# A change to a kernel

A Trainium2 kernel in raw Bass. Each change is traced through the code before it is run; then its result is given, and at the end why.

## The inputs

From the reference program:

~~~python
kernel_name = 'mk_conv_seq_d2_conv_nhwc512_r4_3c9ce2'
~~~

The reference program's inputs, by name, type and shape:

~~~text
x: float32 [4, 32, 32, 128]
L0_conv_attn_mask: float32 [16, 64, 64]
L0_conv_norm1_g: float32 [128]
L0_conv_norm1_b: float32 [128]
L0_conv_qkv_w: float32 [384, 128]
L0_conv_qkv_b: float32 [384]
L0_conv_proj_w: float32 [128, 128]
L0_conv_proj_b: float32 [128]
L0_conv_norm2_g: float32 [128]
L0_conv_norm2_b: float32 [128]
L0_conv_fc1_w: float32 [1024, 128]
L0_conv_fc1_b: float32 [1024]
L0_conv_fc2_w: float32 [128, 512]
L0_conv_fc2_b: float32 [128]
L1_conv_Wq: float32 [128, 16]
L1_conv_bq: float32 [16]
L1_conv_Wk: float32 [128, 16]
L1_conv_bk: float32 [16]
L1_conv_Wv: float32 [128, 128]
L1_conv_bv: float32 [128]
L1_conv_gamma: float32 [1]
~~~

## The kernel

This version passes the check below. Parts that the changes do not touch are left out, as marked.

~~~python
from contextlib import ExitStack
import concourse.bass as bass
import numpy as np
from concourse import mybir
F32 = mybir.dt.float32
F16 = mybir.dt.float16
BF16 = mybir.dt.bfloat16
ALU = mybir.AluOpType
ACT = mybir.ActivationFunctionType
AX = mybir.AxisListType
B, H, W, DIM = 4, 32, 32, 128
WIN, SHIFT = 8, 4
HEADS, HD = 16, 8
NWIN = (H // WIN) * (W // WIN)
WTOK = WIN * WIN
PAIRS = NWIN * B // 2
TOK = B * H * W
CHUNK = 512
CHUNKS = TOK // CHUNK
TPC = CHUNK // 128
HIDDEN = 4 * DIM
HBLK = HIDDEN // 128
CQK = DIM // 8
NB = H * W
BT = NB // 128
# ... lines 26 to 31 stand in the diff
def at(start, size):
    return bass.ds(start, size)
def build(nc, t):
    ctx = ExitStack()
    with ctx:
        def sb(name, shape, dt=F32):
            return ctx.enter_context(nc.sbuf_tensor(name, shape, dt))
        def sem(name):
            return ctx.enter_context(nc.semaphore(name))
        qkv_w = sb("qkv_w", [128, 3 * DIM])
        qkv_b = sb("qkv_b", [33, 3 * DIM])
        g1b1 = sb("g1b1", [128, 4])
        w_scaled = sb("w_scaled", [128, 2 * HIDDEN])
        qkv_w16 = sb("qkv_w16", [128, 2, 3 * DIM], F16)
        qkv_b16 = sb("qkv_b16", [33, 3 * DIM], F16)
        sel33 = sb("sel33", [33, 128], F16)
        rope = sb("rope", [128, 2, 2, HD])
        ident = sb("ident", [128, 128])
        ident16 = sb("ident16", [128, 128], F16)
        identb = sb("identb", [128, 128], BF16)
        proj_w = sb("proj_w", [64, 2, DIM])
        proj_b = sb("proj_b", [128, DIM])
        fc1_w = sb("fc1_w", [128, 2 * HIDDEN])
        fc1_w16 = sb("fc1_w16", [128, 2, 2 * HIDDEN], F16)
        fc1_b = sb("fc1_b", [128, 2 * HBLK])
        fc1_bias = sb("fc1_bias", [128, 2 * HBLK])
        fc2_w = sb("fc2_w", [128, HBLK, DIM])
        fc2_ws = sb("fc2_ws", [128, HBLK, DIM])
        cols = sb("cols", [128, 4])
        fg_w = sb("fg_w", [128, 2, 64])
        fg_b = sb("fg_b", [64, 4])
        wv = sb("wv", [128, DIM])
        ln_const = sb("ln_const", [128, 3, TPC])
        ones = sb("ones", [128, 128])
# ... lines 66 to 69 left out
        x_all = sb("x_all", [128, PAIRS, DIM])
        a_all = sb("a_all", [128, PAIRS, 2, HP, HD])
        until_mlp = ExitStack()
        xn_all = until_mlp.enter_context(nc.sbuf_tensor("xn_all", [128, PAIRS, 2, 128], F16))
        v_hi = until_mlp.enter_context(nc.sbuf_tensor("v_hi", [128, 2, HP, 2, 2, HD + 1], F16))
        v_lo = until_mlp.enter_context(nc.sbuf_tensor("v_lo", [128, 2, HP, 2, 2, HD + 1], F16))
        ps = ctx.enter_context(nc.psum_tensor("ps", [128, 8, 512], F32))
        loaded = sem("loaded")
        x_loaded = [sem(f"x_loaded{c}") for c in range(CHUNKS)]
# ... lines 79 to 114 left out
        def wait(eng, s, value):
            if not isinstance(value, int) or value > 0:
                eng.wait_ge(s, value)
        N_LOADS = 20
        with ExitStack() as st:
            def tmp(name, shape, dt=F32):
                return st.enter_context(nc.sbuf_tensor(name, shape, dt))
# ... lines 122 to 131 left out
            with nc.Block() as block:
                @block.sync
                def _(sp):
                    for c in range(CHUNKS):
                        sp.dma_start(x_all[:, TPC * c:TPC * c + TPC, :],
                                     t["x"][:, TPC * c:TPC * c + TPC, :]).then_inc(x_loaded[c], 16)
                        if c == 0:
                            for dst, name in ((qkv_w, "qkv_w"), (qkv_b, "qkv_b"), (g1b1, "g1b1"), (ident16, "ident16"),
                                              (ident, "ident"), (sel33, "sel33")):
                                sp.dma_start(dst[:], t[name]).then_inc(loaded, 16)
                    for dst, name in ((rope, "rope"), (mask_f, "mask"), (identb, "identb"), (proj_w, "proj_w"),
# ... lines 143 to 145 left out
                        sp.dma_start(dst[:], t[name]).then_inc(loaded, 16)
                @block.vector
                def _(dve):
# ... lines 149 to 157 left out
                    def ready(c):
                        dve.wait_ge(ln_turned, c + 1)
                        dve.tensor_copy(xn_all[:, TPC * c:TPC * c + TPC].rearrange("p t s q -> p (t s q)"),
                                        ps[:, c % 2, :].bitcast(F16)).then_inc(ln_ready, 1)
# ... lines 162 to 181 left out
                    dve.tensor_copy(qkv_w16[:, 0, :], w_scaled[:, 0:3 * DIM]).then_inc(prep_dve, 1)
# ... lines 183 to 205 left out
                    dve.tensor_tensor(fc1_bias[:], ps[:, 3, 0:2 * HBLK], fc1_b[:], ALU.add).then_inc(prep_dve, 1)
# ... lines 207 to 209 left out
                    dve.tensor_scalar(fc2_ws[:], fc2_w[:], 1.0 / WSCALE, None, ALU.mult).then_inc(prep_dve, 1)
# ... lines 211 to 213 left out
                    dve.tensor_tensor(mrest[:], m, mask16[:, 0], ALU.subtract).then_inc(prep_dve, 1)
# ... lines 215 to 217 left out
                    dve.tensor_tensor(mask16[:, 2], mrest[:], mask16[:, 1], ALU.subtract).then_inc(prep_dve, 1)
# ... lines 219 to 252 left out
                def _(act):
                    for c in range(CHUNKS):
# ... lines 255 to 258 left out
                        act.activation(xh[:, c % 2, :], xn[:, c % 2, :], ACT.Copy).then_inc(ln_hi, 1)
# ... lines 260 to 277 left out
        with ExitStack() as st:
            def tmp(name, shape, dt=F32):
                return st.enter_context(nc.sbuf_tensor(name, shape, dt))
# ... lines 281 to 288 left out
            mx = tmp("mx", [128, 2, HEADS])
# ... lines 290 to 302 left out
            def steps(eng, body):
                for n in range(FIRST, LOOP_FROM):
                    body(n, n // 2, n % 2)
                with eng.Fori(LOOP_FROM // 2, LOOP_TO // 2) as it:
                    for u in range(2):
                        body(it * 2 + u, it, u)
                for n in range(LOOP_TO, LAST + 1):
                    body(n, n // 2, n % 2)
            def valid(n, lag):
                return not isinstance(n, int) or 0 <= n - lag < PAIRS
            def turned_keys(copy, u, groups):
                for j in groups:
                    rows = slice(ROWS * j, ROWS * j + ROWS)
                    last = copy(k_t[rows, u, j], t1_ps[rows, 1])
                return last
            with nc.Block() as block:
                @block.tensor
                def _(pe):
                    pe.wait_ge(ln_ready, CHUNKS)
# ... lines 322 to 324 left out
                    def project(out, i, cols):
# ... lines 326 to 328 left out
                        return pe.matmul(out, sel33[:], qkv_b16[:, cols], start=False, stop=True,
                                         skip_group_check=True)
# ... lines 331 to 347 left out
                    def body(n, it, u, parts):
# ... lines 349 to 395 left out
                def _(dve):
# ... lines 397 to 401 left out
                    def body(n, it, u):
# ... lines 403 to 411 left out
                        if valid(n, 0):
# ... lines 413 to 418 left out
                            dve.tensor_scalar(hi, mx[:, u, :], -1.0 / MSCALE, None, ALU.mult).then_inc(mhi_done, 1)
                            dve.wait_ge(mhi_done, n + 1)
                            dve.scalar_tensor_tensor(out=lo, in0=mx[:, u, :], scalar=-1.0 / MSCALE, in1=hi,
                                                     op0=ALU.mult, op1=ALU.subtract).then_inc(mlo_done, 1)
                        if valid(n, 2):
                            dve.wait_ge(vhi_done, n - 1)
                            for e in range(2):
                                rows = slice(64 * e, 64 * e + 64)
# ... lines 427 to 434 left out
                        if valid(n, 3):
                            i = n - 3
                            dve.wait_ge(pv_done, n - 2)
                            for r in range(2):
                                rows = slice(64 * r, 64 * r + 64)
# ... lines 440 to 442 left out
                            for r in range(2):
                                rows = slice(64 * r, 64 * r + 64)
# ... lines 445 to 451 left out
                def _(act):
# ... lines 453 to 456 left out
                    def body(n, it, u):
                        v = 1 - u
                        if valid(n, 1):
                            act.wait_ge(st_done, n)
                            wait(act, plo_done, n - 2)
                            act.activation(e_buf[:, v], ps[:, ST_BANK:ST_BANK + 2, :].rearrange("p b (h q) -> p (b h) q", h=8),
                                           ACT.Exp).then_inc(exp_done, 1)
                        if valid(n, -1):
                            act.wait_ge(qt_ready, n + 2)
                            turned_keys(copy, v, (2, 3)).then_inc(ka_ready, 1)
                        if valid(n, 0):
                            act.wait_ge(t2_done, n + 1)
                            copy(q_t2[:, u], t2_ps).then_inc(q2_ready, 1)
                        if valid(n, 1):
                            act.wait_ge(v_done, n)
                            wait(act, pv_done, n - 2)
                            for e in range(2):
                                rows = slice(64 * e, 64 * e + 64)
                                last = copy(v_hi[rows, v, :, e, :, 0:HD],
                                            v_ps[rows, :].rearrange("p (h r d) -> p h r d", r=2, d=HD))
                            last.then_inc(vhi_done, 1)
                        if valid(n, -2):
                            act.wait_ge(r_done, n + 3)
                            copy(q_rows[:, u, :, 0:16].rearrange("p h (r d) -> p h r d", r=2),
                                 rot[:, u, 0].unsqueeze(2).broadcast_to([128, HEADS, 2, HD]))
                            copy(k_rows[:, u].rearrange("p h (r d) -> p h r d", d=HD)[:, :, 0:3:2, :],
                                 rot[:, u, 1].unsqueeze(2).broadcast_to([128, HEADS, 2, HD])).then_inc(hi_done, 1)
                        if valid(n, 1):
                            act.wait_ge(exp_done, n)
                            wait(act, pv_done, n - 2)
                            copy(p_hi[:, v], e_buf[:, v]).then_inc(phi_done, 1)
                    steps(act, body)
                @block.gpsimd
                def _(pool):
                    pool.wait_ge(rows_set, 4)
                    def body(n, it, u):
                        v = 1 - u
                        if valid(n, -1):
                            pool.wait_ge(hi_done, n + 2)
                            pool.tensor_tensor(q_rows[:, v, :, 16:24], rot[:, v, 0], q_rows[:, v, :, 0:8], ALU.subtract)
                            pool.memset(q_rows[:, v, :, MAXROW:MAXROW + 2], 0.0)
                            pool.tensor_tensor(k_rows[:, v, :, 8:16], rot[:, v, 1], k_rows[:, v, :, 0:8], ALU.subtract)\
                                .then_inc(lo_done, 1)
                        if valid(n, -2):
                            pool.wait_ge(rope_done, n + 3)
                            wait(pool, hi_done, n + 1)
                            pool.tensor_tensor(
                                rot[:, u].rearrange("p a h (s d) -> p (a h) s d", s=2),
                                ta[:, u].rearrange("p a h (s d) -> p (a h) s d", s=2),
                                tb[:, u].rearrange("p a h (s d) -> p (a h) s d", s=2)[:, :, ::-1, :], ALU.add)\
                                .then_inc(r_done, 1)
                        if valid(n, 2):
                            pool.wait_ge(phi_done, n - 1)
                            pool.tensor_tensor(p_lo[:, u], e_buf[:, u], p_hi[:, u], ALU.subtract).then_inc(plo_done, 1)
                    steps(pool, body)
        until_mlp.close()
        x2_all = sb("x2_all", [128, B, NWIN, WTOK])
# ... lines 514 to 534 left out
        x2_done = sem("x2_done")
        with ExitStack() as st:
            def tmp(name, shape, dt=F32):
                return st.enter_context(nc.sbuf_tensor(name, shape, dt))
# ... lines 539 to 555 left out
            def steps(eng, body):
                body(0, 0, True, False)
                body(1, 1, True, True)
                with eng.Fori(1, CHUNKS // 2) as it:
                    for u in range(2):
                        body(it * 2 + u, u, True, True)
                body(CHUNKS, 0, False, True)
            with nc.Block() as block:
                @block.gpsimd
                def _(pool):
                    pool.wait_ge(norm_done, PAIRS)
                    def body(c, u, front, back):
                        if not front:
                            return
                        wait(pool, a_turned, c - 1)
                        pool.tensor_copy(a_s[:, u].rearrange("p t e d -> p (t e d)"),
                                         a_all[:, at(c * TPC, TPC)].rearrange("p t e h d -> p (t e h d)"))\
                            .then_inc(a_ready, 1)
                        wait(pool, x1_ready, c - 1)
                        pool.tensor_tensor(xb[:, u], x_all[:, at(c * TPC, TPC)],
                                           proj_b[:].unsqueeze(1).broadcast_to([128, TPC, DIM]), ALU.add).then_inc(xb_ready, 1)
                        pool.wait_ge(l2_stats, c * 2 + 2)
                        wait(pool, l2_norm, c - 1)
                        pool.tensor_tensor(veps[:, u, :], mv[:, u, :, 1], ln_const[:, 1, :], ALU.add).then_inc(l2_pool, 1)
                        pool.tensor_tensor(nmean[:, u, :], mv[:, u, :, 0], ln_const[:, 2, :], ALU.mult).then_inc(l2_pool, 1)
                        pool.wait_ge(l2_pool, c * 3 + 2)
                        pool.tensor_tensor(rstd[:, u, :], veps[:, u, :], ln_const[:, 0, :], ALU.pow).then_inc(l2_pool, 1)
                        pool.wait_ge(l2_pool, c * 3 + 3)
                        pool.tensor_tensor(nmr[:, u, :], nmean[:, u, :], rstd[:, u, :], ALU.mult).then_inc(l2_rstd, 1)
                        pool.wait_ge(l2_hi, c + 1)
                        wait(pool, l2_turned, c - 1)
                        pool.tensor_tensor(yl[:, u, :], yn[:, u, :], yh[:, u, :], ALU.subtract).then_inc(l2_lo, 1)
                    steps(pool, body)
                @block.tensor
                def _(pe):
                    pe.wait_ge(norm_done, PAIRS)
                    def fc1(c, u, k, bank, done):
# ... lines 593 to 595 left out
                        last.then_inc(done, 1)
                    def fc2(c, k):
                        pe.wait_ge(h_done, c * HBLK + k + 1)
                        pe.matmul(ps[:, 7, :], fc2_ws[:, k, :], hid[:, k % 2, :], start=(k == 0), stop=False,
                                  skip_group_check=True).then_inc(h_used, 1)
                    def body(c, u, front, back):
                        if front:
                            pe.wait_ge(a_ready, c + 1)
                            wait(pe, at_act, c)
                            wait(pe, at_dve, c)
                            for k in range(2 * TPC):
                                last = pe.matmul(ps[0:64, k // 4, 128 * (k % 4):128 * (k % 4) + 128],
                                                 a_s[:, u, k // 2, k % 2, :], ident[:], start=(k % 4 == 0), stop=True,
                                                 skip_group_check=True)
                            last.then_inc(a_turned, 1)
                        if back:
                            b = c - 1
                            v = 1 - u
                            for k in range(HBLK):
                                if k == 0:
                                    pe.wait_ge(l2_ready, b + 1)
                                wait(pe, silu_done, b * HBLK + (k - 1) if not isinstance(b, int) or b * HBLK + k > 1 else 0)
                                fc1(b, v, HBLK + k, 3 + 2 * (k % 2), gate_done)
                                wait(pe, h_done, b * HBLK + (k - 1) if not isinstance(b, int) or b * HBLK + k > 1 else 0)
                                fc1(b, v, k, 4 + 2 * (k % 2), up_done)
                                if k == 1:
                                    wait(pe, x2_done, b)
                                if k >= 1:
                                    fc2(b, k - 1)
                        if front:
                            pe.wait_ge(at_act, c + 1)
                            pe.wait_ge(at_dve, c + 1)
                            wait(pe, l2_ready, c)
                            for k in range(TPC):
                                for r in range(2):
                                    last = pe.matmul(ps[:, 2, 128 * k:128 * k + 128],
                                                     a_t[:, u, r, 2 * k:2 * k + 2, :],
                                                     proj_w[:, r, :], start=(k == 0 and r == 0), stop=(r == 1),
                                                     skip_group_check=True)
# ... lines 635 to 652 left out
                def _(dve):
                    def body(c, u, front, back):
                        if front:
                            dve.wait_ge(a_turned, c + 1)
                            wait(dve, prj_done, c - 1)
                            dve.tensor_copy(a_t[:, u, :, 0:TPC, :], ps[0:64, 0, :].rearrange("p (k r q) -> p r k q", r=2, q=64))\
                                .then_inc(at_dve, 1)
                        if back:
                            b = c - 1
                            for k in range(HBLK):
                                dve.wait_ge(up_done, b * HBLK + k + 1)
                                dve.wait_ge(silu_done, b * HBLK + k + 1)
                                if k >= 2 or not isinstance(b, int) or b > 0:
                                    dve.wait_ge(h_used, b * HBLK + k - 1)
                                dve.scalar_tensor_tensor(out=hid[:, k % 2, :], in0=ps[:, 4 + 2 * (k % 2), :],
                                                         scalar=fc1_bias[:, k:k + 1], in1=sg[:, k % 2, :], op0=ALU.add,
                                                         op1=ALU.mult).then_inc(h_done, 1)
                        if front:
                            dve.wait_ge(prj_done, c + 1)
                            dve.wait_ge(xb_ready, c + 1)
                            wait(dve, mlp_done, c - 1)
                            dve.tensor_tensor(x1[:, u].rearrange("p t q -> p (t q)"), ps[:, 2, :],
                                              xb[:, u].rearrange("p t q -> p (t q)"), ALU.add).then_inc(x1_ready, 1)
                            dve.wait_ge(x1_ready, c + 1)
                            wait(dve, l2_rstd, c - 1)
# ... lines 678 to 686 left out
                            wait(dve, l2_lo, c - 1)
                            for k in range(TPC):
                                last = dve.tensor_scalar(yn[:, u, 128 * k:128 * k + 128], x1[:, u, k, :],
                                                         rstd[:, u, k:k + 1], nmr[:, u, k:k + 1], ALU.mult, ALU.add)
                            last.then_inc(l2_norm, 1)
                            dve.wait_ge(l2_turned, c + 1)
                            dve.tensor_copy(y_t[:, u].rearrange("p s q -> p (s q)"), ps[:, 2, :].bitcast(F16))\
                                .then_inc(l2_ready, 1)
                    steps(dve, body)
                @block.scalar
                def _(act):
                    def body(c, u, front, back):
                        if front:
                            act.wait_ge(a_turned, c + 1)
                            wait(act, prj_done, c - 1)
                            act.activation(a_t[:, u, :, TPC:2 * TPC, :],
                                           ps[0:64, 1, :].rearrange("p (k r q) -> p r k q", r=2, q=64), ACT.Copy).then_inc(at_act, 1)
                        if back:
                            b = c - 1
                            for k in range(HBLK):
                                act.wait_ge(gate_done, b * HBLK + k + 1)
                                if k >= 2 or not isinstance(b, int) or b > 0:
                                    act.wait_ge(h_done, b * HBLK + k - 1)
                                act.activation(sg[:, k % 2, :], ps[:, 3 + 2 * (k % 2), :], ACT.Silu,
                                               bias=fc1_bias[:, HBLK + k:HBLK + k + 1], scale=1.0 / WSCALE)\
                                    .then_inc(silu_done, 1)
                        if front:
                            act.wait_ge(l2_norm, c + 1)
                            wait(act, l2_turned, c - 1)
                            act.activation(yh[:, u, :], yn[:, u, :], ACT.Copy).then_inc(l2_hi, 1)
                        if back:
                            b = c - 1
                            act.wait_ge(mlp_done, b + 1)
                            act.activation(x2_all[:, :, at(b * 2, 2), :],
                                           ps[:, 7, :].rearrange("p (w b q) -> p b w q", w=2, b=B),
# ... lines 722 to 909 stand in the diff
    pos = np.arange(WIN, dtype=np.float32)
    ang = pos[:, None] * inv
    rows = np.broadcast_to(ang[:, None, :], (WIN, WIN, d1)).reshape(WTOK, d1)
    cols = np.broadcast_to(ang[None, :, :], (WIN, WIN, d1)).reshape(WTOK, d1)
    a = np.concatenate([rows, cols], 1).astype(np.float32)
    cos, sin = np.cos(a), np.sin(a)
    c = np.concatenate([cos, cos], 1)
    s = np.concatenate([sin, -sin], 1)
    table = np.stack([c, s]) / WSCALE
    both = np.stack([table * HD ** -0.5, table], 2)
    both = np.concatenate([both, both], 1)
    return np.ascontiguousarray(both.transpose(1, 0, 2, 3)).astype(np.float32)
def kernel(**inputs):
    import concourse.bacc as bacc
    from concourse.bass_utils import run_bass_kernel_spmd
    def a(name):
        return np.asarray(inputs[name])
    def L0(name):
        return a("L0_conv_" + name)
    def L1(name):
        return a("L1_conv_" + name)
    x = np.roll(a("x"), (-SHIFT, -SHIFT), (1, 2))
    nh, nw = H // WIN, W // WIN
    x = x.reshape(B, nh, WIN, nw, WIN, DIM).transpose(1, 3, 0, 2, 4, 5).reshape(PAIRS, 2 * WTOK, DIM)
    ch = np.arange(DIM).reshape(HP, 2, HD).transpose(1, 0, 2).reshape(DIM)
    qkv_w, qkv_b = L0("qkv_w"), L0("qkv_b")
    proj = L0("proj_w")[:, ch].T.reshape(2, 64, DIM).transpose(1, 0, 2)
    mask = L0("attn_mask")
    both = np.stack([mask.transpose(1, 0, 2), mask.transpose(2, 0, 1)], 1)
    fc1_b = L0("fc1_b").reshape(2 * HBLK, 128).T
    zero = np.zeros(DIM, np.float32)
# ... lines 941 to 944 left out
    data = {
        "x": x.transpose(1, 0, 2),
        "qkv_w": qkv_w.T,
        "qkv_b": np.broadcast_to(qkv_b, (33, 3 * DIM)),
        "g1b1": np.stack([L0("norm1_g"), L0("norm1_b"), L0("norm2_g"), L0("norm2_b")], 1),
        "ident16": np.eye(128, dtype=np.float16),
        "ident": np.eye(128, dtype=np.float32),
# ... lines 952 to 956 left out
        "proj_b": np.broadcast_to(L0("proj_b"), (128, DIM)),
        "fc1_w": L0("fc1_w").T,
        "fc1_b": fc1_b,
        "fc2_w": L0("fc2_w").T.reshape(HBLK, 128, DIM).transpose(1, 0, 2),
        "cols": np.stack([L0("fc2_b"), np.broadcast_to(L1("gamma"), (DIM,)), L1("bv"), zero], 1),
        "fg_w": np.stack([np.tile(L1("Wq"), (1, 4)), np.tile(L1("Wk"), (1, 4))], 1),
        "fg_b": np.stack([np.tile(L1("bq"), 4), np.tile(L1("bk"), 4), lo_f, lo_g], 1),
        "wv": L1("Wv"),
        "ln_const": np.broadcast_to(np.array([-0.5, EPS, -1], np.float32)[:, None], (128, 3, TPC)),
# ... lines 966 to 978 left out
~~~

## The check

Each version is built for the chip and then run in the instruction-level simulator with its race detector on. The run must end, and the outputs must be finite and agree with the reference within bounds. A version can fail by a data race, a semaphore race, a deadlock, NaN or inf, wrong values, a read of memory that it has not written, or a refusal by the build. The simulator fills memory that was never written with NaN and refuses most reads of bytes that still belong to an earlier tile.

## Change 1, to the kernel above

~~~diff
--- before.py
+++ after.py
@@ -26,6 +26,7 @@
 EPS = 1e-5
 WSCALE = 64.0
 MSCALE = 256.0
+RSCALE = 1024.0
 ROWS = 32
 HP = HEADS // 2
 MAXROW = 3 * HD
@@ -722,188 +723,252 @@
                                            ACT.Identity, bias=cols[:, 0:1], scale=1.0).then_inc(x2_done, 1)
                     steps(act, body)
         xs_ready = sem("xs_ready")
+        xg_done = sem("xg_done")
         fg_done = sem("fg_done")
-        fg_f32 = sem("fg_f32")
         fg_hi = sem("fg_hi")
         fg_ready = sem("fg_ready")
         v4_done = sem("v4_done")
-        v_ready = sem("v_ready")
+        v4_ready = sem("v4_ready")
         s4_done = sem("s4_done")
         max4_done = sem("max4_done")
+        mh_tmp = sem("mh_tmp")
+        mh_ready = sem("mh_ready")
         mt_done = sem("mt_done")
-        mrow_tmp = sem("mrow_tmp")
         mrow_ready = sem("mrow_ready")
         st4_done = sem("st4_done")
         exp4_done = sem("exp4_done")
         sum_done = sem("sum_done")
         pv4_done = sem("pv4_done")
         den_done = sem("den_done")
-        rden_done = sem("rden_done")
-        scaled_done = sem("scaled_done")
+        o_raw_ready = sem("o_raw_ready")
+        rec4_done = sem("rec4_done")
+        r_turned = sem("r_turned")
+        div_done = sem("div_done")
         o_ready = sem("o_ready")
         stored = [sem(f"stored{u}") for u in range(2)]
         pads_set = sem("pads_set")
-        KR = 97
+        SUMS = BT - 1
+        E_BUFS = 4
         with ExitStack() as st:
             def tmp(name, shape, dt=F32):
                 return st.enter_context(nc.sbuf_tensor(name, shape, dt))
-            xs = tmp("xs", [128, NB])
+            xs = tmp("xs", [128, 2, NB])
+            xg = tmp("xg", [128, 2, NB])
+            gbv = tmp("gbv", [128, 1])
             fg = tmp("fg", [64, 2, NB])
             fgh = tmp("fgh", [64, 2, NB], F16)
-            f_rows = tmp("f_rows", [128, NB], F16)
-            g_rows = tmp("g_rows", [128, NB], F16)
-            val = tmp("val", [128, BT, DIM])
+            f_rows = tmp("f_rows", [128, 2, NB], F16)
+            g_rows = tmp("g_rows", [128, 2, NB], F16)
+            val = tmp("val", [128, 2, BT, DIM])
             mx = tmp("mx4", [128, BT])
-            mtmp = tmp("mtmp", [128, NB], F16)
-            e4 = tmp("e4", [128, 3, NB])
+            mh = tmp("mh", [128, BT, 64], F16)
+            e4 = tmp("e4", [128, E_BUFS, NB])
             acc = tmp("acc", [128, 2, NB])
-            rden = tmp("rden", [128, NB])
-            o4 = tmp("o4", [128, NB])
+            o_raw = tmp("o_raw", [128, NB])
+            gamma_s = tmp("gamma_s", [128, 1])
+            rec4 = tmp("rec4", [128, BT])
+            rh = tmp("rh", [128, 2, BT], F16)
+            o4 = tmp("o4", [128, 2, 512])
             ob = tmp("ob", [128, 2, NB])
-            def batches(eng, body):
-                with eng.Fori(0, B // 2) as it:
+            S4, ST4, PV4, AUX = 0, 2, 4, 6
+            def two(bank, rows=slice(0, 128)):
+                return ps[rows, bank:bank + 2, :].rearrange("p a b -> p (a b)")
+            def steps(eng, body):
+                body(-1, -1, 1, False, True)
+                with eng.Fori(0, (B - 2) // 2) as it:
                     for u in range(2):
-                        body(it * 2 + u, it, u)
+                        body(it * 2 + u, it, u, True, True)
+                body(B - 2, B // 2 - 1, 0, True, True)
+                body(B - 1, B // 2 - 1, 1, True, False)
             with nc.Block() as block:
                 @block.gpsimd
                 def _(pool):
-                    pool.memset(f_rows[64:128, :], 0.0).then_inc(pads_set, 1)
-                    pool.memset(g_rows[64:128, :], 0.0).then_inc(pads_set, 1)
-                    pool.wait_ge(pads_set, 2)
-                    for r in (64, 96):
-                        pool.memset(g_rows[r:r + 1, :], MSCALE).then_inc(pads_set, 1)
-                    pool.wait_ge(pads_set, 4)
-                    pool.wait_ge(x2_done, CHUNKS)
-                    pool.sem_inc(o_ready, 1)
-                    def body(b, it, u):
-                        pool.wait_ge(o_ready, b + 1)
-                        pool.tensor_copy(xs[:], x2_all[:, at(b, 1)].rearrange("p a w q -> p (a w q)")).then_inc(xs_ready, 1)
+                    for k, (rows, value) in enumerate(((f_rows[64:128], 0.0), (g_rows[64:128], 0.0), (mh[:], 0.0),
+                                                       (g_rows[64:65], MSCALE), (g_rows[96:97], MSCALE))):
+                        wait(pool, pads_set, k)
+                        pool.memset(rows, value).then_inc(pads_set, 1)
+                    def fixed_place(b, u):
+                        pool.tensor_copy(xs[:, u], x2_all[:, at(b, 1)].rearrange("p a w q -> p (a w q)")).then_inc(xs_ready, 1)
+                    def body(b, half, u, cur, nxt):
+                        if not cur:
+                            pool.wait_ge(pads_set, 5)
+                            pool.wait_ge(x2_done, CHUNKS)
+                            for k in range(2):
+                                fixed_place(k, k)
+                            return
                         for k in range(1, BT):
                             pool.wait_ge(exp4_done, b * BT + k + 1)
-                            a = e4[:, 0, :] if False else None
-                            pool.wait_ge(sum_done, b * BT + k)
-                            pool.tensor_tensor(acc[:, k % 2, :], acc[:, (k + 1) % 2, :], e4[:, k % 3, :], ALU.add)\
-                                .then_inc(sum_done, 1)
-                    batches(pool, body)
+                            if k == 1:
+                                wait(pool, den_done, b)
+                                pool.tensor_tensor(acc[:, 1, :], e4[:, 0, :], e4[:, 1, :], ALU.add).then_inc(sum_done, 1)
+                            else:
+                                pool.wait_ge(sum_done, b * SUMS + k - 1)
+                                pool.tensor_tensor(acc[:, k % 2, :], acc[:, (k + 1) % 2, :], e4[:, k % E_BUFS, :], ALU.add)\
+                                    .then_inc(sum_done, 1)
+                            if k == 4 and (not isinstance(b, int) or b + 2 < B):
+                                pool.wait_ge(xg_done, b + 1)
+                                fixed_place(b + 2, u)
+                    steps(pool, body)
                 @block.tensor
                 def _(pe):
-                    pe.wait_ge(pads_set, 4)
-                    def body(b, it, u):
-                        pe.wait_ge(xs_ready, b + 1)
+                    pe.wait_ge(pads_set, 5)
+                    def out4(b, u, m):
+                        pe.wait_ge(exp4_done, b * BT + m + 1)
+                        if m == 0:
+                            wait(pe, o_raw_ready, b)
                         for k in range(2):
-                            for n in range(2):
-                                last = pe.matmul(ps[0:64, 2 * k + n, :], fg_w[:, k, :], xs[:, 512 * n:512 * n + 512],
-                                                 start=True, stop=True)
-                            last.then_inc(fg_done, 1)
+                            last = pe.matmul(ps[:, PV4 + k, :], val[:, u, m, :], e4[:, m % E_BUFS, 512 * k:512 * k + 512],
+                                             start=(m == 0), stop=(m == BT - 1))
+                        last.then_inc(pv4_done, 1)
+                    def body(b, half, u, cur, nxt):
+                        v = 1 - u
+                        if nxt:
+                            pe.wait_ge(xs_ready, b + 2)
+                            for k, bank in enumerate((S4, ST4)):
+                                for n in range(2):
+                                    last = pe.matmul(ps[0:64, bank + n, :], fg_w[:, k, :],
+                                                     xs[:, v, 512 * n:512 * n + 512], start=True, stop=True)
+                                last.then_inc(fg_done, 1)
+                            wait(pe, div_done, b * 2)
+                            wait(pe, v4_ready, b + 1)
+                            for n in range(BT):
+                                last = pe.matmul(ps[:, AUX + n // 4, 128 * (n % 4):128 * (n % 4) + 128],
+                                                 xs[:, v, 128 * n:128 * n + 128], wv[:], start=(n % 4 == 0), stop=True,
+                                                 skip_group_check=True)
+                            last.then_inc(v4_done, 1)
+                            pe.wait_ge(fg_hi, b * 2 + 4)
                         for n in range(BT):
-                            last = pe.matmul(ps[:, 4 + n // 4, 128 * (n % 4):128 * (n % 4) + 128],
-                                             xs[:, 128 * n:128 * n + 128], wv[:], start=(n % 4 == 0), stop=True,
-                                             skip_group_check=True)
-                        last.then_inc(v4_done, 1)
-                        pe.wait_ge(v_ready, b + 1)
-                        pe.wait_ge(fg_ready, b * 2 + 2)
-                        for n in range(BT):
-                            if n >= 2:
-                                pe.wait_ge(max4_done, b * BT + n - 1)
-                            for m in range(2):
-                                last = pe.matmul(ps[:, 4 + 2 * (n % 2) + m, :], f_rows[0:64, 128 * n:128 * n + 128],
-                                                 g_rows[0:64, 512 * m:512 * m + 512], start=True, stop=True)
-                            last.then_inc(s4_done, 1)
-                        pe.wait_ge(max4_done, b * BT + BT)
-                        for n in range(BT):
-                            last = pe.matmul(ps[64:128, n // 4, 128 * (n % 4):128 * (n % 4) + 128],
-                                             mx[:, n:n + 1].broadcast_to([128, 64]), ident[:], start=(n % 4 == 0),
-                                             stop=True, skip_group_check=True)
-                        last.then_inc(mt_done, 1)
-                        pe.wait_ge(mrow_ready, b * 2 + 2)
-                        def pv(m):
-                            pe.wait_ge(exp4_done, b * BT + m + 1)
-                            for k in range(2):
-                                last = pe.matmul(ps[:, 2 + k, :], val[:, m, :], e4[:, m % 3, 512 * k:512 * k + 512],
-                                                 start=(m == 0), stop=(m == BT - 1))
-                            last.then_inc(pv4_done, 1)
-                        for m in range(BT):
-                            if m >= 2:
-                                pe.wait_ge(exp4_done, b * BT + m - 1)
-                            for k in range(2):
-                                last = pe.matmul(ps[:, 4 + 2 * (m % 2) + k, :], g_rows[0:KR, 128 * m:128 * m + 128],
-                                                 f_rows[0:KR, 512 * k:512 * k + 512], start=True, stop=True)
-                            last.then_inc(st4_done, 1)
-                            if m >= 1:
-                                pv(m - 1)
-                        pv(BT - 1)
-                        pe.wait_ge(sum_done, b * BT + BT)
-                        for k in range(2):
-                            last = pe.matmul(ps[:, k, :], ones[:], acc[:, (BT - 1) % 2, 512 * k:512 * k + 512],
-                                             start=True, stop=True)
-                        last.then_inc(den_done, 1)
-                    batches(pe, body)
+                            if cur:
+                                if n == 0:
+                                    pe.wait_ge(mrow_ready, b + 1)
+                                wait(pe, exp4_done, b * BT + n)
+                                for k in range(2):
+                                    last = pe.matmul(ps[:, ST4 + k, :], g_rows[:, u, 128 * n:128 * n + 128],
+                                                     f_rows[:, u, 512 * k:512 * k + 512], start=True, stop=True)
+                                last.then_inc(st4_done, 1)
+                                if n >= 1:
+                                    out4(b, u, n - 1)
+                            if nxt:
+                                if n == 0:
+                                    pe.wait_ge(fg_ready, b * 2 + 4)
+                                wait(pe, max4_done, b * BT + BT + n)
+                                for m in range(2):
+                                    last = pe.matmul(ps[:, S4 + m, :], f_rows[0:64, v, 128 * n:128 * n + 128],
+                                                     g_rows[0:64, v, 512 * m:512 * m + 512], start=True, stop=True)
+                                last.then_inc(s4_done, 1)
+                        if cur:
+                            out4(b, u, BT - 1)
+                            pe.wait_ge(sum_done, b * SUMS + SUMS)
+                            if nxt:
+                                pe.wait_ge(v4_ready, b + 2)
+                            wait(pe, div_done, b * 2)
+                            for n in range(BT):
+                                last = pe.matmul(ps[:, AUX, n:n + 1], acc[:, (BT - 1) % 2, 128 * n:128 * n + 128],
+                                                 ones[:, 0:1], start=(n == 0), stop=True, skip_group_check=True)
+                            last.then_inc(den_done, 1)
+                        if nxt:
+                            pe.wait_ge(mh_ready, b + 2)
+                            for n in range(BT):
+                                last = pe.matmul(ps[64:128, S4 + n // 4, 128 * (n % 4):128 * (n % 4) + 128], mh[:, n, :],
+                                                 ident16[:], start=(n % 4 == 0), stop=True, skip_group_check=True)
+                            last.then_inc(mt_done, 1)
+                        if cur:
+                            pe.wait_ge(rec4_done, b * 3 + 3)
+                            for n in range(BT):
+                                for k in range(2):
+                                    last = pe.matmul(ps[:, AUX + n // 4, 128 * (n % 4):128 * (n % 4) + 128],
+                                                     rh[:, k, n:n + 1].broadcast_to([128, 128]), ident16[:],
+                                                     start=(n % 4 == 0 and k == 0), stop=(k == 1), skip_group_check=True)
+                            last.then_inc(r_turned, 1)
+                    steps(pe, body)
                 @block.vector
                 def _(dve):
-                    def body(b, it, u):
-                        for k, rows in ((0, f_rows), (1, g_rows)):
-                            dve.wait_ge(fg_f32, b * 2 + k + 1)
-                            dve.tensor_copy(fgh[:, k, :], fg[:, k, :]).then_inc(fg_hi, 1)
-                            dve.wait_ge(fg_hi, b * 2 + k + 1)
-                            dve.scalar_tensor_tensor(out=rows[0:64, :], in0=fgh[:, k, :], scalar=fg_b[:, 2 + k:3 + k],
-                                                     in1=fg[:, k, :], op0=ALU.mult, op1=ALU.add).then_inc(fg_ready, 1)
-                        for n in range(BT):
-                            dve.wait_ge(s4_done, b * BT + n + 1)
-                            dve.tensor_reduce(mx[:, n:n + 1],
-                                              ps[:, 4 + 2 * (n % 2):6 + 2 * (n % 2), :].rearrange("p a b -> p (a b)"),
-                                              AX.X, ALU.max).then_inc(max4_done, 1)
-                        dve.wait_ge(mt_done, b + 1)
-                        m64 = ps[64:65, 0:2, :].rearrange("p a b -> p (a b)")
-                        m96 = ps[96:97, 0:2, :].rearrange("p a b -> p (a b)")
-                        dve.tensor_scalar(mtmp[96:97, :], m96, -1.0 / MSCALE, None, ALU.mult).then_inc(mrow_tmp, 1)
-                        dve.tensor_scalar(f_rows[64:65, :], m64, -1.0 / MSCALE, None, ALU.mult).then_inc(mrow_ready, 1)
-                        dve.wait_ge(mrow_tmp, b + 1)
-                        dve.scalar_tensor_tensor(out=f_rows[96:97, :], in0=m96, scalar=-1.0 / MSCALE,
-                                                 in1=mtmp[96:97, :], op0=ALU.mult, op1=ALU.subtract)\
-                            .then_inc(mrow_ready, 1)
-                        dve.wait_ge(exp4_done, b * BT + 1)
-                        dve.tensor_copy(acc[:, 0, :], e4[:, 0, :]).then_inc(sum_done, 1)
-                        dve.wait_ge(den_done, b + 1)
-                        dve.reciprocal(rden[:], ps[:, 0:2, :].rearrange("p a b -> p (a b)")).then_inc(rden_done, 1)
-                        dve.wait_ge(rden_done, b + 1)
-                        dve.wait_ge(pv4_done, b * BT + BT)
-                        dve.tensor_tensor(o4[:], ps[:, 2:4, :].rearrange("p a b -> p (a b)"), rden[:], ALU.mult)\
-                            .then_inc(scaled_done, 1)
-                        dve.wait_ge(scaled_done, b * 2 + 1)
-                        dve.tensor_scalar(rden[:], o4[:], cols[:, 2:3], cols[:, 1:2], ALU.add, ALU.mult)\
-                            .then_inc(scaled_done, 1)
-                        dve.wait_ge(scaled_done, b * 2 + 2)
-                        dve.wait_ge(stored[u], it * 16 + 16)
-                        dve.tensor_tensor(ob[:, u, :], rden[:], xs[:], ALU.add).then_inc(o_ready, 1)
-                    batches(dve, body)
+                    dve.wait_ge(pads_set, 5)
+                    dve.tensor_tensor(gbv[:], cols[:, 1:2], cols[:, 2:3], ALU.mult).then_inc(pads_set, 1)
+                    dve.tensor_scalar(gamma_s[:], cols[:, 1:2], 1.0 / RSCALE, None, ALU.mult).then_inc(pads_set, 1)
+                    dve.wait_ge(pads_set, 7)
+                    def body(b, half, u, cur, nxt):
+                        v = 1 - u
+                        if nxt:
+                            for k, rows in ((0, f_rows), (1, g_rows)):
+                                dve.wait_ge(fg_hi, b * 2 + k + 3)
+                                dve.scalar_tensor_tensor(out=rows[0:64, v, :], in0=fgh[:, k, :],
+                                                         scalar=fg_b[:, 2 + k:3 + k], in1=fg[:, k, :], op0=ALU.mult,
+                                                         op1=ALU.add).then_inc(fg_ready, 1)
+                            for n in range(BT):
+                                dve.wait_ge(s4_done, b * BT + BT + n + 1)
+                                dve.tensor_reduce(mx[:, n:n + 1], two(S4), AX.X, ALU.max).then_inc(max4_done, 1)
+                            dve.wait_ge(max4_done, b * BT + 2 * BT)
+                            dve.tensor_scalar(mh[:, :, 0], mx[:], -1.0 / MSCALE, None, ALU.mult).then_inc(mh_tmp, 1)
+                            dve.wait_ge(mh_tmp, b + 2)
+                            dve.scalar_tensor_tensor(out=mh[:, :, 32], in0=mx[:], scalar=-1.0 / MSCALE, in1=mh[:, :, 0],
+                                                     op0=ALU.mult, op1=ALU.subtract).then_inc(mh_ready, 1)
+                        if cur:
+                            dve.wait_ge(den_done, b + 1)
+                            dve.reciprocal(rec4[:], ps[:, AUX, 0:BT]).then_inc(rec4_done, 1)
+                            dve.wait_ge(rec4_done, b * 3 + 1)
+                            dve.tensor_scalar(rh[:, 0, :], rec4[:], RSCALE, None, ALU.mult).then_inc(rec4_done, 1)
+                            dve.wait_ge(rec4_done, b * 3 + 2)
+                            dve.scalar_tensor_tensor(out=rh[:, 1, :], in0=rec4[:], scalar=RSCALE, in1=rh[:, 0, :],
+                                                     op0=ALU.mult, op1=ALU.subtract).then_inc(rec4_done, 1)
+                        if nxt:
+                            dve.wait_ge(mt_done, b + 2)
+                            dve.tensor_copy(f_rows[64:128, v, :], two(S4, slice(64, 128))).then_inc(mrow_ready, 1)
+                        if cur:
+                            dve.wait_ge(r_turned, b + 1)
+                            dve.wait_ge(o_raw_ready, b + 1)
+                            for k in range(2):
+                                dve.tensor_tensor(o4[:, k, :], o_raw[:, 512 * k:512 * k + 512], ps[:, AUX + k, :], ALU.mult)\
+                                    .then_inc(div_done, 1)
+                            dve.wait_ge(stored[u], half * 32 + 32)
+                            for k in range(2):
+                                dve.wait_ge(div_done, b * 2 + k + 1)
+                                dve.scalar_tensor_tensor(out=ob[:, u, 512 * k:512 * k + 512], in0=o4[:, k, :],
+                                                         scalar=gamma_s[:], in1=xg[:, u, 512 * k:512 * k + 512],
+                                                         op0=ALU.mult, op1=ALU.add).then_inc(o_ready, 1)
+                    steps(dve, body)
                 @block.scalar
                 def _(act):
-                    def body(b, it, u):
-                        for k in range(2):
-                            act.wait_ge(fg_done, b * 2 + k + 1)
-                            act.activation(fg[:, k, :], ps[0:64, 2 * k:2 * k + 2, :].rearrange("p a b -> p (a b)"),
-                                           ACT.Identity, bias=fg_b[:, k:k + 1], scale=1.0).then_inc(fg_f32, 1)
-                        act.wait_ge(v4_done, b + 1)
-                        act.activation(val[:].rearrange("p n d -> p (n d)"), ps[:, 4:6, :].rearrange("p a b -> p (a b)"),
-                                       ACT.Copy).then_inc(v_ready, 1)
-                        for m in range(BT):
-                            act.wait_ge(st4_done, b * BT + m + 1)
-                            if m >= 3:
-                                act.wait_ge(pv4_done, b * BT + m - 2)
-                                act.wait_ge(sum_done, b * BT + m - 2)
-                            act.activation(e4[:, m % 3, :], ps[:, 4 + 2 * (m % 2):6 + 2 * (m % 2), :]
-                                           .rearrange("p a b -> p (a b)"), ACT.Exp).then_inc(exp4_done, 1)
-                    batches(act, body)
+                    act.wait_ge(pads_set, 7)
+                    def body(b, half, u, cur, nxt):
+                        v = 1 - u
+                        if nxt:
+                            for k, bank in enumerate((S4, ST4)):
+                                act.wait_ge(fg_done, b * 2 + k + 3)
+                                wait(act, fg_ready, b * 2 + 2)
+                                for dst, done in ((fg, None), (fgh, fg_hi)):
+                                    last = act.activation(dst[:, k, :], two(bank, slice(0, 64)), ACT.Identity,
+                                                          bias=fg_b[:, k:k + 1], scale=1.0)
+                                last.then_inc(fg_hi, 1)
+                            act.wait_ge(v4_done, b + 2)
+                            act.activation(val[:, v].rearrange("p n d -> p (n d)"), two(AUX), ACT.Copy).then_inc(v4_ready, 1)
+                        if cur:
+                            for m in range(BT):
+                                act.wait_ge(st4_done, b * BT + m + 1)
+                                if m >= E_BUFS:
+                                    act.wait_ge(pv4_done, b * BT + m - E_BUFS + 1)
+                                    act.wait_ge(sum_done, b * SUMS + max(m - E_BUFS, 1))
+                                act.activation(e4[:, m % E_BUFS, :], two(ST4), ACT.Exp).then_inc(exp4_done, 1)
+                                if m == 0:
+                                    act.activation(xg[:, u, :], xs[:, u, :], ACT.Identity, bias=gbv[:], scale=1.0)\
+                                        .then_inc(xg_done, 1)
+                            act.wait_ge(pv4_done, b * BT + BT)
+                            wait(act, div_done, b * 2)
+                            act.activation(o_raw[:], two(PV4), ACT.Copy).then_inc(o_raw_ready, 1)
+                    steps(act, body)
                 @block.sync
                 def _(sp):
                     for u in range(2):
-                        sp.sem_inc(stored[u], 16)
-                    def body(b, it, u):
-                        sp.wait_ge(o_ready, b + 2)
-                        sp.dma_start(t["out"][at(b, 1)].rearrange("a p n -> (a p) n"), ob[:, u, :]).then_inc(stored[u], 16)
-                    batches(sp, body)
+                        sp.sem_inc(stored[u], 32)
+                    def body(b, half, u, cur, nxt):
+                        if cur:
+                            for k in range(2):
+                                sp.wait_ge(o_ready, b * 2 + k + 1)
+                                sp.dma_start(t["out"][at(b, 1), :, 512 * k:512 * k + 512].rearrange("a p n -> (a p) n"),
+                                             ob[:, u, 512 * k:512 * k + 512]).then_inc(stored[u], 16)
+                    steps(sp, body)
                     for u in range(2):
-                        sp.wait_ge(stored[u], 16 * (B // 2 + 1))
+                        sp.wait_ge(stored[u], 32 * (B // 2 + 1))
 def _rope_tables():
     d1 = HD // 4
     inv = (10000.0 ** (-(np.arange(d1, dtype=np.float32) / d1))).astype(np.float32)
~~~

### Trace

1. The diff in order.
 - New constant `RSCALE`.
 - Semaphores: `fg_f32`, `mrow_tmp`, `rden_done`, `scaled_done` go. `xg_done`, `mh_tmp`, `mh_ready`, `o_raw_ready`, `rec4_done`, `r_turned`, `div_done` come, and `v_ready` becomes `v4_ready`.
 - Tensors: `xs`, `f_rows`, `g_rows`, `val` get two slots and `e4` four. `xg`, `gbv`, `mh`, `o_raw`, `gamma_s`, `rec4`, `rh` are new.
 - PSUM: `S4` = banks 0-1, `ST4` = 2-3, `PV4` = 4-5, `AUX` = 6-7.
 - `steps` overlaps batch b with the front of b+1: b = -1, a loop with b = 0 and 1, then 2 and 3.
 - All five engine bodies are rewritten, with two stores per batch.

2. Space. The block goes from about 62 KiB to about 85 KiB (xs 8, xg 8, fg 8, fgh 4, f_rows 4, g_rows 4, val 8, mh 1, e4 16, acc 8, o_raw 4, o4 4, ob 8). Printed persistent tensors are near 75 KiB, 48 of them `x_all`, `a_all`, `x2_all`. Lines 66 to 69 are left out, but about 208 KiB is usable, so the margin is wide.

3. Are the constants written before use? Pool chains five memsets on `pads_set`. DVE waits for 5, writes `gbv` and `gamma_s` to reach 7, and ACT and DVE both wait for 7. PE waits for 5. Every wait is met only by the full ordered count. Both slots of rows 64..127 and all of `mh` are initialised.

4. First trip, b = -1, v = 0. Pool gives `xs_ready` 2. PE needs 1, writes f to banks 0-1 and g to 2-3, then v4 to 6-7. ACT writes `fg` and `fgh`, so `fg_hi` reaches 2; PE waits `b * 2 + 4` = 2 before reusing banks 0-1. Could DVE see an unfinished `fg`, since only the second activation increments? ScalarE is strict FIFO, and the increment sits on the later instruction; phase one has the same form with two copies before `hi_done`. DVE takes `fg_hi` 1 and 2, giving `fg_ready` 2; PE waits for 2. S4 is single buffered: product n waits `max4_done` n.

5. Maximum row. `mh[:, n, 0]` and `mh[:, n, 32]` hold the high and low part of -mx/256. The matmul with `ident16` puts column j of `mh` on partition 64+j, so rows 64 and 96 get them and the rest get zeros. `g_rows` holds 256 on just those rows, so the 128-row contraction yields score minus max. The value dependency is covered by `max4_done` 8 and `mh_tmp` 1. Rewriting `mh` next time follows a DVE wait on `mt_done`.

6. Body b+1's f projection writes `ps[0:64, 0:2]` while DVE may still copy `ps[64:128, 0:2]` into `f_rows`; PE has no wait between. Is this a bank conflict? The Trainium skill's PSUM page gives collisions per bank and 32-partition quadrant, with different quadrants of one bank measured clean. Quadrants 0-1 meet 2-3 here, and `first_mm` clears only written quadrants. ACT reading 0:64 beside that copy is likewise disjoint. The first full-height S4 product comes after `mrow_ready, b + 1` in the same n = 0 trip, except in body -1, where no earlier copy exists.

7. ST4 and e4 at b = 0. Product n waits `exp4_done` n; n = 0 also follows `fg_hi` 4, so g has been read. Exp m = 4 overwrites slot 0: `pv4_done` 1 and `sum_done` 1, the sum that read slots 0 and 1. m = 5 asks sum 1, m = 6 sum 2, m = 7 sum 3: the exact readers. For b = 1, m = 0..3, ACT has waited `pv4_done` 8 and PE waited `sum_done` 7 before any new `st4_done`. Closed transitively.

8. Sums. k = 1 writes `acc[:, 1]` after `den_done` b; k = 7 ends at `acc[:, 1]`, which PE reads as `(BT - 1) % 2` = 1. Seven increments per batch agree with `SUMS`. Only Pool now increments `sum_done`.

9. AUX. v4 of b+1 waits `div_done` 2b and `v4_ready` b+1; den waits `v4_ready` b+2; the turned reciprocal waits `rec4_done` 3b+3, after the den columns were read. Flags: only `n % 4 == 0 and k == 0` clears bank bits. For n = 1, k = 0 finds clear bits and overwrites, then k = 1 adds. Each column holds hi+lo of 1024/den, and `gamma_s` divides by 1024. The den column n lands on partitions as queries of block n, matching `rh[:, k, n]`. Each DVE operation has at most one PSUM input.

10. Slot reuse. `xs[:, u]` is refilled at k = 4 after `xg_done` b+1; PE's fg and v4 reads precede the st4 that released it. `xg[:, u]` for b+2 follows st4, which follows `mrow_ready` b+3, issued by DVE after batch b's output. `val[:, v]` follows `pv4_done` 8b. For batch 0, out4 is covered by `v4_ready` 1 in body 0. `xs_ready` ends at 4, enough for body 2's b+2 = 4.

11. Same-engine reuse of `o4`: the next division rewrites it without a wait on `o_ready`. VectorE is strict FIFO, and between the two DVE has waited on events caused by its own later increments (`fg_ready` to `s4_done`, or `rec4_done` in body 3). The read is over.

12. Output. `stored[u]` starts at 32; b = 2 waits 64, which needs both of b = 0's DMAs. The final wait is 96 = 32 + 64. `o_ready` values 2b+1 and 2b+2 match the two stores.

13. Deadlock, middle body b = 1. PE order is fg, v4, loop, den, mt, r. DVE order is fg_ready, max, mh, den, rh, row copy, division. ACT order is fg, v4, exps, o_raw. Den comes before PE's wait on `mh_ready`, which DVE gives before its wait on `den_done`; mt comes before PE's wait on `rec4_done`, which DVE gives before its wait on `mt_done`. Exp m = 4 needs out4(0), issued after st 1. Pool's `xg_done` comes after exp 0. No cycle appears. Body 3 skips each next-batch wait on every engine.

14. The riskiest access is the quadrant-split use of banks 0-1, closed by the disjoint slices and `pe.wait_ge(mrow_ready, b + 1)`. No fault was found on the printed lines, so the forecast is a pass.

Verdict before the run: it passes the check (chance of passing: 85 in 100).

### Result

The version passed the check.

## Why change 1 passed

A near version failed with a data race:

~~~text
PsumBankConflict: PSUM bank conflict (core 0): PE WRITE(ps) and the earlier Activation READ(ps) both use PSUM bank 6, partitions 0-31, and nothing orders them: the earlier instruction is Activation instruction #357 and engine PE is only synchronized with Activation instructions through #356.
Prior Instruction I-4931 : ACT Activation wait:S[v4_done]>=1 out=[dt.float32@val_set:[[2048, 128], [1, 1024]]] in=[dt.float32@ps_set+3072:[[4096, 128], [1, 1024]], 0, 1, 0] func=ActivationFunctionType.Copy  update:S[v4_ready]++1
[cut]
~~~

From that version to this one:

~~~diff
--- before.py
+++ after.py
@@ -806,5 +806,5 @@
                                 pool.tensor_tensor(acc[:, k % 2, :], acc[:, (k + 1) % 2, :], e4[:, k % E_BUFS, :], ALU.add)\
                                     .then_inc(sum_done, 1)
-                            if k == 4 and not isinstance(b, int):
+                            if k == 4 and (not isinstance(b, int) or b + 2 < B):
                                 pool.wait_ge(xg_done, b + 1)
                                 fixed_place(b + 2, u)
@@ -831,4 +831,5 @@
                                 last.then_inc(fg_done, 1)
                             wait(pe, div_done, b * 2)
+                            wait(pe, v4_ready, b + 1)
                             for n in range(BT):
                                 last = pe.matmul(ps[:, AUX + n // 4, 128 * (n % 4):128 * (n % 4) + 128],
@@ -861,4 +862,5 @@
                             if nxt:
                                 pe.wait_ge(v4_ready, b + 2)
+                            wait(pe, div_done, b * 2)
                             for n in range(BT):
                                 last = pe.matmul(ps[:, AUX, n:n + 1], acc[:, (BT - 1) % 2, 128 * n:128 * n + 128],
~~~

The place most easily broken is banks 6 and 7 (`AUX`), shared by the value projection, the denominators and the turned reciprocals. The deciding rule is from the Trainium skill's PSUM page: two engines on one bank and 32-partition quadrant at once collide, so something must order them.

In body -1, PE writes the projection and ACT copies it out by `val[:, v]`, under `v4_done` 1, giving `v4_ready` 1. PE's other waits in that body (`fg_hi` 2, `fg_ready`, `max4_done`, `mh_ready`) do not follow that copy. In body 0 PE rewrites bank 6 at once, since `wait(pe, div_done, b * 2)` is void at 0. The line that holds it is `wait(pe, v4_ready, b + 1)`, here a wait for 1.

The near version lacks it. Its message names the ACT copy with `wait:S[v4_done]>=1`, bank 6, partitions 0-31, and PE synchronised only through the instruction before it. The PE instruction is cut; it is likely body 0's projection.

The added `wait(pe, div_done, b * 2)` before the denominators guards another pair. In body 3, where no next projection runs, it holds bank 6 until batch 2's division has read it. No run shows that pair.

On a chip. No chip run of this version is shown, and a pass in the simulator leaves that open.

The trace in hindsight. The forecast was right. Step 9 decided it: "v4 of b+1 waits `div_done` 2b and `v4_ready` b+1" is the order that the near version lacked. Step 9 lists the denominators' wait on `v4_ready` but leaves out their `div_done` wait, the one that counts in body 3. Step 14 calls the quadrant-split use of banks 0-1 the riskiest; the near run broke in bank 6. The pass settles, for the simulator, the doubts in step 6 about disjoint quadrants and step 13 about deadlock. Step 2 relied on lines 66 to 69 for space; the build accepted the total.

To carry over. When a change pipelines batches through a shared PSUM bank and 32-partition quadrant, check for each new write that the writer waits on the last reader's completion, in the first trip too, where a wait counted from zero is void.
